# A change to a kernel

A Trainium2 kernel in raw Bass. Each change is traced through the code before it is run; then its result is given, and at the end why.

## The inputs

The reference program's inputs, by name, type and shape:

~~~text
x: float32 [3125, 256]
src: int32 [53125]
dst: int32 [53125]
L0_gnn_w: float32 [1]
L0_gnn_W1: float32 [64, 256]
L0_gnn_W2: float32 [32, 64]
L0_gnn_W3: float32 [256, 32]
L0_mix_Wq: float32 [256, 256]
L0_mix_Wkv: float32 [512, 256]
L0_mix_Wproj: float32 [256, 256]
L0_mix_bproj: float32 [256]
L0_ffn_router_w: float32 [8, 256]
L0_ffn_w1: float32 [8, 256, 256]
L0_ffn_b1: float32 [8, 256]
L0_ffn_w2: float32 [8, 256, 256]
L0_ffn_b2: float32 [8, 256]
~~~

## The kernel

This version passes the check below. Parts that the changes do not touch are left out, as marked.

~~~python
from contextlib import ExitStack
import concourse.bass as bass
import concourse.mybir as mybir
from concourse.alu_op_type import AluOpType as ALU
F32, F16, BF16 = mybir.dt.float32, mybir.dt.float16, mybir.dt.bfloat16
I32, U32 = mybir.dt.int32, mybir.dt.uint32
ACT = mybir.ActivationFunctionType
AX_X = mybir.AxisListType.X
N, D = 3125, 256
NE = 53125
TP = 125
NT = N // TP
J = 5
G = NT // J
EC = NE // TP
P = 128
BT = 18
ST = NT * BT
H1, H2 = 64, 32
NX = 8
HD = 32
EPS = 1e-5
PU = 5
BATCHES = EC // PU
OB = 4
HALF = (EC + 1) // 2
MAGIC = 12582912.0
CA, CB = 3 * TP, 2 * TP
SPAN = [(0, CA), (CA, CA + CB)]
NOWHERE = 600.0
SPILL_BANKS = [(0, 7), (7, 13), (13, 19), (19, 25)]
assert EC % PU == 0 and BATCHES % OB == 1 and NT % 2 == 1 and ST <= 512
def build(nc, a, out):
    ztab = nc.dram_tensor("ztab", (N, 3 * H1), BF16, kind="Internal").ap()
    with ExitStack() as ctx:
        def sb(name, shape, dt=F32):
            return ctx.enter_context(nc.sbuf_tensor(name, shape, dt))
        def sem(name):
            return ctx.enter_context(nc.semaphore(name))
        bank = [ctx.enter_context(nc.psum_tensor(f"bank{i}", [P, 512], F32)) for i in range(8)]
        m0, m1, h0, h1, y0, y1, agg_ps, lg_ps = bank
        yslot = [b[0:TP, 0:D] for b in (y0, y1)]
        hbank = (m0, m1, h0)
        c0, c1 = h1, lg_ps
        by_token = [c0[0:TP, 0:D], c0[0:TP, D:2 * D], c1[0:TP, 0:D], c1[0:TP, D:2 * D], c0[0:TP, 0:D]]
        xb = sb("xb", [TP, NT, D])
        z = sb("z", [TP, NT, H1])
        class Region:
            def __init__(self, name, words):
                self.t, self.at, self.words = sb(name, [P, words]), 0, words
            def restart(self):
                self.at = 0
                return self
            def take(self, rows, n, dt=F32):
                words = n if dt in (F32, I32) else (n + 1) // 2
                v = self.t[0:rows, self.at:self.at + words]
                self.at += words
                assert self.at <= self.words
                return v if dt == F32 else v.bitcast(dt)[:, 0:n]
        r = Region("region_xn", NT * D)
        xnT_all = r.take(P, NT * 2 * TP)
        r.restart()
        tT = r.take(P, 2 * J * TP).rearrange("p (k n) -> p k n", k=2)
        hT = r.take(P, 4 * J * TP).rearrange("p (s f n) -> p s f n", s=2, f=2)
        h1T = r.take(H1, J * TP)
        h2T = r.take(H2, J * TP)
        combT = r.take(NX, J * TP)
        r = Region("region_buckets", NT * EC + 1)
        flat_boh = r.take(TP, NT * EC, F16)
        flat_cnt = r.take(TP, NT * EC, F16)
        boh = flat_boh.rearrange("p (b c) -> p b c", b=NT)
        cnt = flat_cnt.rearrange("p (b c) -> p b c", b=NT)
        r.restart()
        moh = r.take(TP, OB * PU * ST, F16).rearrange("p (b u n) -> p b u n", b=OB, u=PU)
        eqh = r.take(TP, OB * P * PU, F16).rearrange("p (b n u) -> p b n u", b=OB, u=PU)
        soh1 = r.take(TP, OB * P * PU, F16).rearrange("p (b u n) -> p b u n", b=OB, u=PU)
        soh2 = r.take(TP, OB * P * PU, F16).rearrange("p (b n u) -> p b n u", b=OB, u=PU)
        r.restart()
        x2 = r.take(TP, J * D).rearrange("p (j d) -> p j d", j=J)
        tk = r.take(TP, J * D).rearrange("p (j d) -> p j d", j=J)
        acc = r.take(TP, J * D).rearrange("p (j d) -> p j d", j=J)
        mctx = r.take(P, 2 * P).rearrange("p (c n) -> p c n", c=2)
        eq = r.take(P, 4 * TP).rearrange("p (s n) -> p s n", s=2)
        qp = r.take(P, 4 * TP).rearrange("p (s n) -> p s n", s=2)
        den = r.take(P, 4 * TP).rearrange("p (s n) -> p s n", s=2)
        qn = r.take(P, 4 * TP).rearrange("p (s n) -> p s n", s=2)
        hs = r.take(TP, J * H1).rearrange("p (j h) -> p j h", j=J)
        noh = r.take(P, 2 * TP * BT, BF16).rearrange("p (s n c) -> p s n c", s=2, c=BT)
        r = Region("region_rows", J * BT * 3 * H1 // 2)
        prod = r.take(TP, NT * HALF).rearrange("p (b c) -> p b c", b=NT)
        xn = r.take(TP, 2 * D).rearrange("p (s d) -> p s d", s=2)
        kb = r.take(TP, 2 * D).rearrange("p (s d) -> p s d", s=2)
        vb = r.take(TP, 2 * D).rearrange("p (s d) -> p s d", s=2)
        ek = r.take(TP, 2 * D).rearrange("p (s d) -> p s d", s=2)
        r.restart()
        spill_rows = r.take(TP, 3 * H1, BF16).rearrange("p (s h) -> p s h", s=3)
        spill_rhs = r.take(TP, 3 * NT * H1, BF16).rearrange("p (s b h) -> p s b h", s=3, b=NT)
        spill_oh = r.take(TP, TP, BF16)
        spill_in = r.take(TP, NT, BF16)
        spill_dst = r.take(TP, 1, I32)
        r.restart()
        rows = r.take(P, J * BT * 3 * H1, BF16).rearrange("p (r s h) -> p r s h", r=J * BT, s=3)
        r = Region("region_w1", NX * 2 * D)
        zparts = r.take(TP, NT * 3 * H1, BF16).rearrange("p (t s h) -> p t s h", t=NT, s=3)
        zrest = r.take(TP, NT * H1).rearrange("p (t h) -> p t h", t=NT)
        r.restart()
        w1 = r.take(P, NX * 2 * D).rearrange("p (e k f) -> p e k f", e=NX, k=2)
        r = Region("region_w2", NX * 2 * D)
        src = r.take(TP, EC, I32)
        dst = r.take(TP, EC, I32)
        rnd = r.take(TP, EC)
        tile_of = r.take(TP, EC, F16)
        local = r.take(TP, EC)
        val1 = r.take(TP, EC)
# ... lines 115 to 117 left out
        place_row = r.take(TP, EC, F16)
        spilled = r.take(TP, EC)
        place_col = odd
        spill_tile = pos
        r.restart()
        w2 = r.take(P, NX * 2 * D).rearrange("p (e k f) -> p e k f", e=NX, k=2)
        xnT = sb("xnT", [P, 2, 2, TP])
        wq = sb("wq", [P, 2, D])
        wkv = sb("wkv", [P, 2, 2 * D])
        wp = sb("wp", [P, 2, D])
        w1g = sb("w1g", [P, 2, H1])
        w2g = sb("w2g", [H1, H2])
        w3g = sb("w3g", [H2, D])
        rw = sb("rw", [P, 2, NX])
        b1 = sb("b1", [P, NX, 2])
        b2 = sb("b2", [NX, D])
        bp = sb("bp", [1, D])
        wself = sb("wself", [TP, 1])
        ident = sb("ident", [P, P])
        before = sb("before", [TP, TP])
        ones = sb("ones", [TP, TP])
        same_head = sb("same_head", [P, P])
        zeros = sb("zeros", [P, 512], BF16)
# ... lines 141 to 171 left out
        ex = sb("ex", [TP, J, NX])
        exs = sb("exs", [TP, J])
        pw = sb("pw", [TP, J, 2])
        pws = sb("pws", [TP, J])
        pick = sb("pick", [TP, 2, J, NX])
        comb = sb("comb", [TP, J, NX])
        edges_in, gnn_in, mix_in, ffn_in, wx_in = map(sem, ("edges_in", "gnn_in", "mix_in", "ffn_in", "wx_in"))
        x_in = [sem(f"x_in{g}") for g in range(G)]
        pool_set, pool_step, dve_step, act_step = map(sem, ("pool_set", "pool_step", "dve_step", "act_step"))
        stats_done, std_done, shift_done, xn_done = map(sem, ("stats_done", "std_done", "shift_done", "xn_done"))
        t1_ready, t1_copied, z_ready, z_copied = map(sem, ("t1_ready", "t1_copied", "z_ready", "z_copied"))
        zpart0_done, zrest_done, zpart1_done, zparts_done, ztab_stored = map(sem, (
            "zpart0_done", "zrest_done", "zpart1_done", "zparts_done", "ztab_stored"))
        counts_ready, totals_ready, eqh_ready, moh_ready, oh_ready, oh2_ready, oh_used, placed, slots_done = map(sem, (
            "counts_ready", "totals_ready", "eqh_ready", "moh_ready", "oh_ready", "oh2_ready", "oh_used", "placed", "slots_done"))
        spill_known, spill_landed, spill_ready, spill_summed, spill_total, spill_added, values_free = map(sem, (
            "spill_known", "spill_landed", "spill_ready", "spill_summed", "spill_total", "spill_added",
            "values_free"))
        spill_step, stats2_done = map(sem, ("spill_step", "stats2_done"))
        xnT_kept, xn_added, kv_ready, kv_read, ek_done, k_done, ctx_used = map(sem, (
            "xnT_kept", "xn_added", "kv_ready", "kv_read", "ek_done", "k_done", "ctx_used"))
        ctx_ready, ctx_masked, mout_ready, mout_done = map(sem, (
            "ctx_ready", "ctx_masked", "mout_ready", "mout_done"))
        q_ready, eq_done, qp_done, den_ready, den_read, den_inv, qn_done, mix_ready, mix_added = map(sem, (
            "q_ready", "eq_done", "qp_done", "den_ready", "den_read", "den_inv", "qn_done", "mix_ready",
            "mix_added"))
        landed = [sem(f"landed{j}") for j in range(J)]
        noh_ready, bucket_used = map(sem, ("noh_ready", "bucket_used"))
        hs_done, g1_ready, g1_done, g2_ready, g2_done, g3_ready, x2_done = map(sem, (
            "hs_done", "g1_ready", "g1_done", "g2_ready", "g2_done", "g3_ready", "x2_done"))
        var2_done, std2_done, tk_done, t3_ready, tT_done = map(sem, (
            "var2_done", "std2_done", "tk_done", "t3_ready", "tT_done"))
        lg_ready, top_done, ex_done, comb_done, ct_ready, ct_done, b2_ready, acc_set = map(sem, (
            "lg_ready", "top_done", "ex_done", "comb_done", "ct_ready", "ct_done", "b2_ready", "acc_set"))
        h_ready, h_done, y_ready, y_read, stored = map(sem, ("h_ready", "h_done", "y_ready", "y_read", "stored"))
        dst_copied = sem("dst_copied")
        passed = sem("passed")
        def tile(x, t):
            return x[:, bass.ds(t, 1), :].rearrange("p a d -> p (a d)")
        def columns(v, n, w):
            return v[:, bass.ds(n * PU, PU)].rearrange("p (a u) -> p a u", a=1).to_broadcast([TP, w, PU])
        block = ctx.enter_context(nc.Block())
        @block.sync
        def _(sp):
            sp.sem_inc(stored, 16)
            sp.dma_start(src, a["src"].rearrange("(p c) -> p c", p=TP)).then_inc(edges_in, 16)
            sp.dma_start(dst, a["dst"].rearrange("(p c) -> p c", p=TP)).then_inc(edges_in, 16)
            for g in range(G):
                sp.dma_start(xb[:, g * J:(g + 1) * J, :],
                             a["x"].rearrange("(g t p) d -> g p t d", p=TP, g=G)[g]).then_inc(x_in[g], 16)
            sp.dma_start(w1g[:], a["W1T"].rearrange("(k p) h -> p k h", p=P)).then_inc(gnn_in, 16)
            sp.dma_start(wself[:], a["w"].rearrange("(a b) -> a b", a=1).to_broadcast([TP, 1])).then_inc(gnn_in, 16)
            sp.dma_start(w2g[:], a["W2T"]).then_inc(gnn_in, 16)
            sp.dma_start(w3g[:], a["W3T"]).then_inc(gnn_in, 16)
            sp.dma_start(wkv[:], a["WkvT"].rearrange("(k p) h -> p k h", p=P)).then_inc(mix_in, 16)
            sp.dma_start(wq[:], a["WqT"].rearrange("(k p) h -> p k h", p=P)).then_inc(mix_in, 16)
            sp.dma_start(wp[:], a["WpT"].rearrange("(k p) h -> p k h", p=P)).then_inc(mix_in, 16)
            sp.dma_start(bp[:], a["bp"].rearrange("(a d) -> a d", a=1)).then_inc(mix_in, 16)
            sp.dma_start(rw[:], a["rT"].rearrange("(k p) h -> p k h", p=P)).then_inc(ffn_in, 16)
            sp.dma_start(b1[:], a["b1T"].rearrange("p (e k) -> p e k", e=NX)).then_inc(ffn_in, 16)
            sp.dma_start(b2[:], a["b2"]).then_inc(ffn_in, 16)
            sp.wait_ge(zparts_done, 1)
            sp.dma_start(ztab.rearrange("(t p) h -> p t h", p=TP),
                         zparts.rearrange("p t s h -> p t (s h)")).then_inc(ztab_stored, 16)
            sp.wait_ge(ztab_stored, 16)
            sp.dma_start(w1, a["w1"].rearrange("e (k p) f -> p e k f", p=P)).then_inc(wx_in, 16)
            sp.wait_ge(values_free, 1)
            sp.dma_start(w2, a["w2"].rearrange("e (k p) f -> p e k f", p=P)).then_inc(wx_in, 16)
            with sp.Fori(0, G) as i:
                sp.wait_ge(y_read, (i + 1) * NX * J + 2)
                sp.dma_start(out.rearrange("(g j p) d -> g p j d", p=TP, j=J)[bass.ds(i, 1), :, :, :]
                             .rearrange("g p j d -> p (g j) d"), acc).then_inc(stored, 16)
                sp.wait_ge(stored, (i + 2) * 16)
                sp.sem_inc(passed, 1)
        @block.gpsimd
        def _(pool):
            nc.gpsimd.memset(ident[:], 0.0).then_inc(pool_step, 1)
            nc.gpsimd.memset(before[:], 1.0).then_inc(pool_step, 1)
            nc.gpsimd.memset(same_head[:], 1.0).then_inc(pool_step, 1)
# ... lines 251 to 276 left out
            def attention_in(t, s):
                pool.wait_ge(xn_done, t + 1)
                pool.sem_inc(passed, 1)
                nc.gpsimd.tensor_tensor(tile(xb, t), tile(xb, t), xn[:, s, :], ALU.add).then_inc(xn_added, 1)
                pool.wait_ge(t1_copied, t + 3)
                nc.gpsimd.tensor_copy(xnT_all[:, bass.ds(t * (2 * TP), 2 * TP)],
                                      xnT[:, s, :, :].rearrange("p k n -> p (k n)")).then_inc(xnT_kept, 1)
                pool.wait_ge(ek_done, t + 1)
                nc.gpsimd.tensor_tensor(kb[:, s, :], kb[:, s, :], ek[:, s, :], ALU.add).then_inc(k_done, 1)
# ... lines 286 to 289 left out
            def second_value(n, b):
                pool.wait_ge(eqh_ready, n + 1)
                pool.sem_inc(passed, 1)
                nc.gpsimd.tensor_tensor(soh2[:, b, :, :], eqh[:, b, :, :], columns(val2, n, P), ALU.mult
                                        ).then_inc(oh2_ready, 1)
# ... lines 295 to 326 left out
        def _(act):
# ... lines 328 to 331 left out
            def normalize(t, s):
                act.wait_ge(xn_added, t + 1)
                nc.scalar.activation(xn[:, s, :], tile(xb, t), ACT.Identity, scale=rstd[:, bass.ds(t, 1)],
                                     bias=shift[:, bass.ds(t, 1)]).then_inc(xn_done, 1)
            def copy_transposed(t, s):
                act.wait_ge(t1_ready, t + 1)
                act.wait_ge(kv_ready, t + 1)
                act.wait_ge(xnT_kept, t + 1)
                nc.scalar.copy(xnT[:, s, :, :], (m0, m1)[s][:, 0:CB].rearrange("p (k n) -> p k n", k=2)
                               ).then_inc(t1_copied, 1)
            def copy_z(t, s):
                act.wait_ge(z_ready, t + 1)
                nc.scalar.copy(tile(z, t), (h0, h1)[s][0:TP, 0:H1]).then_inc(z_copied, 1)
            def k_and_v(t, s):
                kv = (y0, y1)[s]
# ... lines 347 to 349 left out
                nc.scalar.activation(kb[:, s, :], kv[0:TP, 0:D], ACT.Relu)
                nc.scalar.copy(vb[:, s, :], kv[0:TP, D:2 * D]).then_inc(kv_read, 1)
                act.wait_ge(act_step, t + 1)
                nc.scalar.activation(ek[:, s, :], ek[:, s, :], ACT.Exp, scale=-1.0).then_inc(ek_done, 1)
# ... lines 354 to 359 left out
            def step(t, s):
                copy_transposed(t + 1, 1 - s)
                normalize(t + 2, s)
                copy_z(t, s)
                k_and_v(t, s)
# ... lines 365 to 373 left out
            act.wait_ge(z_copied, NT + 2)
            nc.scalar.copy(zparts[:, :, 0, :], z[:]).then_inc(zpart0_done, 1)
            def first_value(n, b):
                act.wait_ge(eqh_ready, n + 1)
                for u in range(PU):
                    last = nc.scalar.activation(soh1[:, b, u, :], eqh[:, b, :, u], ACT.Copy,
                                                scale=val1[:, bass.ds(n * PU + u, 1)])
                last.then_inc(oh_ready, 1)
            with act.Fori(0, BATCHES // OB // 2) as i:
                for b in range(OB):
                    first_value(i * OB + b, b)
            act.wait_ge(zrest_done, 1)
            nc.scalar.copy(zparts[:, :, 1, :], zrest).then_inc(zpart1_done, 1)
            with act.Fori(BATCHES // OB // 2, BATCHES // OB) as i:
                for b in range(OB):
                    first_value(i * OB + b, b)
            first_value(BATCHES - 1, 0)
            for c in range(2):
                act.wait_ge(mout_ready, c + 1)
                nc.scalar.copy(mout[:, c, :], (m0, m1)[c][:, 0:D]).then_inc(mout_done, 1)
            def q_half(t, s):
                act.wait_ge(q_ready, t + 1)
                act.wait_ge(qp_done, t + 1)
                nc.scalar.activation(eq[:, s, :], (m0, m1)[s][:, 0:CB], ACT.Relu, scale=-1.0).then_inc(act_step, 1)
                act.wait_ge(act_step, t + (NT + 1))
                nc.scalar.activation(eq[:, s, :], eq[:, s, :], ACT.Exp, scale=-1.0).then_inc(eq_done, 1)
            with act.Fori(0, NT // 2) as i:
                for s in range(2):
                    q_half(i * 2 + s, s)
            q_half(NT - 1, 0)
            def relu_g1(g):
                act.wait_ge(g1_ready, g + 1)
                nc.scalar.activation(h1T[:, 0:CA], c0[0:H1, 0:CA], ACT.Relu)
                nc.scalar.activation(h1T[:, CA:CA + CB], c1[0:H1, 0:CB], ACT.Relu).then_inc(g1_done, 1)
            def relu_g2(g):
                act.wait_ge(g2_ready, g + 1)
                nc.scalar.activation(h2T[:, 0:CA], c0[0:H2, 0:CA], ACT.Relu)
                nc.scalar.activation(h2T[:, CA:CA + CB], c1[0:H2, 0:CB], ACT.Relu).then_inc(g2_done, 1)
            def token_scale(g):
                act.wait_ge(var2_done, g + 1)
                nc.scalar.activation(std2[:], mv2[:, :, 1], ACT.Sqrt, bias=epsc[:]).then_inc(std2_done, 1)
            def copy_tokens(g):
                for k, (pa, pb) in enumerate(((c0, c1), (y0, y1))):
                    act.wait_ge(t3_ready, g * 2 + (k + 1))
                    nc.scalar.copy(tT[:, k, 0:CA], pa[:, 0:CA])
                    last = nc.scalar.copy(tT[:, k, CA:CA + CB], pb[:, 0:CB])
                last.then_inc(tT_done, 1)
            relu_g1(0)
            relu_g2(0)
            token_scale(0)
            copy_tokens(0)
            def group(i, following):
                def gelu(e):
                    act.wait_ge(y_ready, i * (NX * J) + max(e, 1) * J)
                    for f in range(2):
                        for v, (lo, hi) in enumerate(SPAN):
                            n = 4 * e + 2 * f + v
                            act.wait_ge(h_ready, i * (4 * NX) + (n + 1))
                            nc.scalar.activation(hT[:, e % 2, f, lo:hi], hbank[n % 3][:, 0:hi - lo], ACT.Gelu,
                                                 bias=b1[:, e, f:f + 1]).then_inc(h_done, 1)
                act.wait_ge(top_done, i + 1)
                nc.scalar.activation(ex[:], ex[:], ACT.Exp).then_inc(ex_done, 1)
                gelu(0)
                gelu(1)
                act.wait_ge(ct_ready, i + 1)
                nc.scalar.copy(combT[:, 0:CA], c0[0:NX, 0:CA])
                nc.scalar.copy(combT[:, CA:CA + CB], c1[0:NX, 0:CB]).then_inc(ct_done, 1)
                for e in range(2, NX):
                    gelu(e)
                    if following is not None and e == 6:
                        relu_g1(following)
                        relu_g2(following)
                if following is not None:
                    token_scale(following)
                    copy_tokens(following)
            with act.Fori(0, G - 1) as i:
# ... lines 450 to 452 left out
        def _(dve):
            step = [0]
            def link(ins):
                step[0] += 1
                ins.then_inc(dve_step, 1)
                dve.wait_ge(dve_step, step[0])
            dve.wait_ge(edges_in, 32)
            link(nc.vector.tensor_scalar(rnd, src, 1.0 / TP, 0.5 / TP - 0.5, ALU.mult, ALU.add))
            link(nc.vector.tensor_scalar(tile_of, rnd, MAGIC, -MAGIC, ALU.add, ALU.add))
# ... lines 462 to 485 left out
            nc.vector.tensor_tensor(edges_of[:, 1:NT], end[:, 1:NT], end[:, 0:NT - 1],
                                    ALU.subtract).then_inc(counts_ready, 1)
            dve.wait_ge(totals_ready, 1)
            above, total = agg_ps[0:TP, 0:NT], agg_ps[0:TP, NT:2 * NT]
# ... lines 490 to 522 left out
            dve.wait_ge(zpart0_done, 1)
            nc.vector.tensor_tensor(zrest, z[:], zparts[:, :, 0, :], ALU.subtract).then_inc(zrest_done, 1)
            with dve.Fori(5, 12) as i:
                for b in range(OB):
                    place(i * OB + b, b)
            dve.wait_ge(gnn_in, 64)
            nc.vector.tensor_scalar(z[:], z[:], wself[:, 0:1], None, ALU.mult)
            dve.wait_ge(zpart1_done, 1)
            nc.vector.tensor_tensor(zparts[:, :, 2, :], zrest, zparts[:, :, 1, :],
                                    ALU.subtract).then_inc(zparts_done, 1)
            with dve.Fori(12, BATCHES // OB) as i:
                for b in range(OB):
                    place(i * OB + b, b)
            place(BATCHES - 1, 0)
            dve.wait_ge(placed, 1)
            got1, got2 = h0[:, 0:ST], h1[:, 0:ST]
            link(nc.vector.tensor_scalar(slot_odd[:], got2, float(P), None, ALU.is_ge))
# ... lines 540 to 542 left out
            with dve.If(dve.value_load(spill[0:1, 0:1], min_val=0, max_val=1) > 0):
# ... lines 544 to 557 left out
                for (b0, b1_), ps in zip(SPILL_BANKS, (m0, m1, y0, y1)):
                    last = nc.vector.tensor_tensor(
                        z[:, b0:b1_, :], z[:, b0:b1_, :],
                        ps[0:TP, 0:(b1_ - b0) * H1].rearrange("p (b h) -> p b h", h=H1), ALU.add)
                last.then_inc(spill_added, 1)
                dve.wait_ge(spill_added, 1)
            dve.sem_inc(values_free, 1)
            dve.wait_ge(ctx_ready, 1)
            for c in range(2):
                nc.vector.tensor_tensor(mctx[:, c, :], lg_ps[:, c * P:(c + 1) * P], same_head[:], ALU.mult)
            link(nc.vector.tensor_copy(ksum[:], lg_ps[:, 2 * P:2 * P + 2]))
            for c in range(2):
                last = nc.vector.tensor_scalar(ksb[:, c, :], same_head[:], ksum[:, c:c + 1], None, ALU.mult)
            last.then_inc(ctx_masked, 1)
            def q_whole(t, s):
                dve.wait_ge(eq_done, t + 1)
                dve.wait_ge(qn_done, t + 1)
                nc.vector.scalar_tensor_tensor(qp[:, s, :], (m0, m1)[s][:, 0:CB], 0.0, eq[:, s, :],
                                               ALU.max, ALU.add).then_inc(qp_done, 1)
            def divide(t, s):
                dve.wait_ge(den_ready, t + 3)
                dve.wait_ge(mix_ready, t + 1)
                nc.vector.tensor_scalar(den[:, s, :], (h0, h1)[s][:, 0:CB], 1e-6, None, ALU.max).then_inc(den_read, 1)
                dve.wait_ge(den_read, t + 3)
                nc.vector.reciprocal(den[:, s, :], den[:, s, :]).then_inc(den_inv, 1)
                dve.wait_ge(den_inv, t + 1)
                nc.vector.tensor_tensor(qn[:, s, :], den[:, s, :], qp[:, s, :], ALU.mult).then_inc(qn_done, 1)
            def mix_add(t, s):
                dve.wait_ge(mix_ready, t + 3)
                nc.vector.tensor_tensor(tile(xb, t), tile(xb, t), yslot[s], ALU.add).then_inc(mix_added, 1)
            def q_step(t, s):
                q_whole(t + 1, 1 - s)
                divide(t, s)
                mix_add(t - 1, 1 - s)
# ... lines 592 to 606 left out
            def node_onehots(g, j):
                dve.wait_ge(bucket_used, g * J + J + max(j - 1, 0))
                dve.sem_inc(passed, 1)
                sources = slot_src[:, bass.ds(g * (J * BT) + j * BT, BT)]
                nc.vector.tensor_tensor(noh[:, j % 2, :, :], iota_node[:],
                                        sources.rearrange("p (a c) -> p a c", a=1).to_broadcast([P, TP, BT]),
                                        ALU.is_equal).then_inc(noh_ready, 1)
# ... lines 614 to 618 left out
            def chain(ins):
                count[0] += 1
                ins.then_inc(dve_step, 1)
                dve.wait_ge(dve_step, count[1] * CHAIN + (link0 + count[0]))
            def add_self(g):
                dve.wait_ge(bucket_used, g * J + 2 * J)
                dve.sem_inc(passed, 1)
                nc.vector.tensor_tensor(hs, z[:, bass.ds(g * J, J), :],
                                        agg_ps[0:TP, 0:J * H1].rearrange("p (j h) -> p j h", j=J),
                                        ALU.add).then_inc(hs_done, 1)
            def add_graph(g, tiles):
                for j in tiles:
                    dve.wait_ge(g3_ready, g * J + (2, 2, 4, 4, 5)[j])
                    nc.vector.scalar_tensor_tensor(x2[:, j, :], by_token[j], 0.0, tile(xb, g * J + j),
                                                   ALU.max, ALU.add).then_inc(x2_done, 1)
                for j in tiles:
                    dve.wait_ge(x2_done, g * J + (j + 1))
                    last = nc.vector.bn_stats(stats2[:, j, :], x2[:, j, :]).then_inc(stats2_done, 1)
            def variance(g):
                dve.wait_ge(stats2_done, g * J + J)
                dve.sem_inc(passed, 1)
                for j in range(J):
                    last = nc.vector.bn_aggr(mv2[:, j, :], stats2[:, j, :])
                last.then_inc(var2_done, 1)
            def normalize_tokens(g):
                dve.wait_ge(std2_done, g + 1)
                chain(nc.vector.reciprocal(rstd2[:], std2[:]))
                chain(nc.vector.scalar_tensor_tensor(shift2[:], mv2[:, :, 0], -1.0, rstd2[:], ALU.mult, ALU.mult))
                for j in range(J):
                    last = nc.vector.tensor_scalar(tk[:, j, :], x2[:, j, :], rstd2[:, j:j + 1], shift2[:, j:j + 1],
                                                   ALU.mult, ALU.add)
                last.then_inc(tk_done, 1)
            add_self(0)
            add_graph(0, range(J))
            variance(0)
            normalize_tokens(0)
            link0, count[0] = link0 + count[0], 0
            dve.sem_inc(y_read, 2)
            def group(i, following):
                count[:] = [0, i]
                dve.wait_ge(y_read, i * (NX * J) + 2)
                dve.wait_ge(lg_ready, i + 1)
                chain(nc.vector.tensor_copy(lg[:].rearrange("p j x -> p (j x)"), c0[0:TP, 0:J * NX]))
                dve.sem_inc(passed, 1)
                for j in range(J):
                    last = nc.vector.max(top[:, j, :], lg[:, j, :])
                chain(last)
                dve.sem_inc(passed, 1)
                for j in range(J):
                    nc.vector.max_index(top_at[:, j, :], top[:, j, :], lg[:, j, :])
                nc.vector.tensor_tensor(ex[:], top[:], top[:, :, 0:1].to_broadcast([TP, J, NX]),
                                        ALU.subtract).then_inc(top_done, 1)
                dve.wait_ge(top_done, i + 1)
                chain(nc.vector.tensor_copy(top_atf[:], top_at[:]))
# ... lines 673 to 693 left out
                dve.wait_ge(stored, i * 16 + 16)
                dve.wait_ge(tk_done, i + 1)
                chain(nc.vector.tensor_tensor(acc, x2, tk, ALU.add))
                for j in range(J):
# ... lines 698 to 700 left out
                def add_expert(e, tiles):
                    for j in tiles:
                        q = e * J + j
                        dve.wait_ge(y_ready, i * (NX * J) + (q + J + 1))
                        if e > 0:
                            dve.wait_ge(y_read, i * (NX * J) + (q - J + 3))
                        nc.vector.scalar_tensor_tensor(acc[:, j, :], yslot[q % 2], comb[:, j, e:e + 1], acc[:, j, :],
                                                       ALU.mult, ALU.add).then_inc(y_read, 1)
                if following is None:
                    for e in range(NX):
# ... lines 711 to 714 left out
                for e in range(NX - 1):
                    add_expert(e, range(J))
                    if e + 2 < J:
                        node_onehots(following, e + 2)
                    if e == 4:
                        add_self(following)
                    if e == 5:
                        add_graph(following, range(4))
                add_graph(following, [4])
                variance(following)
                add_expert(NX - 1, range(2))
                normalize_tokens(following)
                add_expert(NX - 1, range(2, J))
                assert count[0] == CHAIN, count[0]
            with dve.Fori(0, G - 1) as i:
                group(i, i + 1)
            group(G - 1, None)
        @block.tensor
        def _(pe):
            def zero(ps, start):
                w = ps.shape[-1]
                return nc.tensor.matmul(ps, zeros[:, 0:ps.shape[0]], zeros[:, 0:w], start=start, stop=not start,
                                        skip_group_check=True)
            pe.sem_inc(oh_used, OB)
# ... lines 739 to 747 left out
            def transpose(t, s):
                pe.wait_ge(xn_done, t + 1)
                pe.wait_ge(t1_copied, t + 1)
                for k in range(2):
                    last = nc.tensor.transpose((m0, m1)[s][:, k * TP:(k + 1) * TP],
                                               xn[:, s, k * P:(k + 1) * P], ident[0:TP, 0:TP])
                last.then_inc(t1_ready, 1)
# ... lines 755 to 775 left out
            def step(t, s):
                transpose(t + 1, 1 - s)
                z_k_v(t, s)
                context(t - 1, 1 - s)
            transpose(0, 0)
            transpose(1, 1)
            pe.wait_ge(gnn_in, 64)
            pe.wait_ge(mix_in, 64)
            z_k_v(0, 0)
            with pe.Fori(0, 2) as i:
# ... lines 786 to 817 left out
            zero(got[0], False)
            zero(got[1], False).then_inc(placed, 1)
            pe.wait_ge(kv_read, NT + 2)
            pe.wait_ge(spill_known, 1)
# ... lines 822 to 843 left out
            def queries(t, s):
                pe.wait_ge(qp_done, t + 1)
                for c in range(2):
                    for k in range(2):
                        last = nc.tensor.matmul((m0, m1)[s][:, c * TP:(c + 1) * TP], wq[:, k, c * P:(c + 1) * P],
                                                xnT_all[:, bass.ds(t * (2 * TP) + k * TP, TP)],
                                                start=(k == 0), stop=(k == 1))
                last.then_inc(q_ready, 1)
            def denominators(t, s):
                pe.wait_ge(qp_done, t + 3)
                pe.wait_ge(den_read, t + 1)
                for c in range(2):
                    last = nc.tensor.matmul((h0, h1)[s][:, c * TP:(c + 1) * TP], ksb[:, c, :],
                                            qp[:, s, c * TP:(c + 1) * TP], start=True, stop=True)
                last.then_inc(den_ready, 1)
            def attend(t, s):
                pe.wait_ge(qn_done, t + 3)
                pe.wait_ge(mix_added, t + 1)
                nc.tensor.matmul(yslot[s], ones[0:1, 0:TP], bp[:], start=True, stop=False)
                for c in range(2):
                    last = nc.tensor.matmul(yslot[s], qn[:, s, c * TP:(c + 1) * TP], mout[:, c, :],
                                            start=False, stop=(c == 1))
                last.then_inc(mix_ready, 1)
            def q_step(t, s):
                queries(t + 2, s)
                denominators(t + 1, 1 - s)
                attend(t, s)
# ... lines 871 to 891 left out
            def graph1(g):
                pe.wait_ge(hs_done, g + 1)
                pe.sem_inc(passed, 1)
                for j in range(J):
                    ps = c0[0:H1, j * TP:(j + 1) * TP] if j < 3 else c1[0:H1, (j - 3) * TP:(j - 2) * TP]
                    last = nc.tensor.transpose(ps, hs[:, j, :], ident[0:TP, 0:TP])
                last.then_inc(g1_ready, 1)
            def graph2(g):
                pe.wait_ge(g1_done, g + 1)
                pe.sem_inc(passed, 1)
                for (lo, hi), ps in zip(SPAN, (c0, c1)):
                    last = nc.tensor.matmul(ps[0:H2, 0:hi - lo], w2g[:], h1T[:, lo:hi], start=True, stop=True)
                last.then_inc(g2_ready, 1)
            def graph3(g, tiles):
                pe.wait_ge(g2_done, g + 1)
                for j in tiles:
                    if j == 4:
                        pe.wait_ge(x2_done, g * J + 2)
                    nc.tensor.matmul(by_token[j], h2T[:, j * TP:(j + 1) * TP], w3g[:],
                                     start=True, stop=True).then_inc(g3_ready, 1)
            def transpose_tokens(g):
                pe.wait_ge(tk_done, g + 1)
                for k, (pa, pb) in enumerate(((c0, c1), (y0, y1))):
                    if k == 1:
                        pe.wait_ge(y_read, g * (NX * J) + 2)
                    for j in range(J):
                        ps = pa[:, j * TP:(j + 1) * TP] if j < 3 else pb[:, (j - 3) * TP:(j - 2) * TP]
                        last = nc.tensor.transpose(ps, tk[:, j, k * P:(k + 1) * P], ident[0:TP, 0:TP])
                    last.then_inc(t3_ready, 1)
            pe.wait_ge(mix_added, NT + 2)
            graph1(0)
            graph2(0)
            graph3(0, range(J))
            transpose_tokens(0)
            pe.wait_ge(wx_in, 32)
            pe.wait_ge(ffn_in, 48)
            pe.sem_inc(h_done, 3)
            pe.sem_inc(y_ready, J)
            def group(i, following):
                pe.wait_ge(tT_done, i + 1)
                for j in range(J):
                    for k in range(2):
                        last = nc.tensor.matmul(c0[0:TP, j * NX:(j + 1) * NX], tT[:, k, j * TP:(j + 1) * TP],
                                                rw[:, k, :], start=(k == 0), stop=(k == 1))
                last.then_inc(lg_ready, 1)
                def first_layer(e):
                    for f in range(2):
                        for v, (lo, hi) in enumerate(SPAN):
                            n = 4 * e + 2 * f + v
                            pe.wait_ge(h_done, i * (4 * NX) + max(n + 1, 3))
                            for k in range(2):
                                last = nc.tensor.matmul(hbank[n % 3][:, 0:hi - lo], w1[:, e, k, f * P:(f + 1) * P],
                                                        tT[:, k, lo:hi], start=(k == 0), stop=(k == 1))
                            last.then_inc(h_ready, 1)
                def second_layer(e):
                    pe.wait_ge(h_done, i * (4 * NX) + (4 * e + 7))
                    for j in range(J):
                        q = e * J + j
                        pe.wait_ge(y_read, i * (NX * J) + (q + 1))
                        for f in range(2):
                            last = nc.tensor.matmul(yslot[q % 2], hT[:, e % 2, f, j * TP:(j + 1) * TP],
                                                    w2[:, e, f, :], start=(f == 0), stop=(f == 1))
                        last.then_inc(y_ready, 1)
                first_layer(0)
                first_layer(1)
                pe.wait_ge(comb_done, i + 1)
                for j in range(J):
                    ps = c0[0:NX, j * TP:(j + 1) * TP] if j < 3 else c1[0:NX, (j - 3) * TP:(j - 2) * TP]
                    last = nc.tensor.transpose(ps, comb[:, j, :], ident[0:TP, 0:TP])
                last.then_inc(ct_ready, 1)
                pe.wait_ge(ct_done, i + 1)
                for j in range(J):
                    if j == 4:
                        pe.wait_ge(acc_set, i * J + 2)
                    nc.tensor.matmul(by_token[j], combT[:, j * TP:(j + 1) * TP], b2[:],
                                     start=True, stop=True).then_inc(b2_ready, 1)
                for e in range(NX):
                    if 1 <= e < NX - 1:
                        first_layer(e + 1)
                    if following is None:
                        second_layer(e)
                        continue
                    if e < J:
                        sum_bucket(following, e)
                    if e == 5:
                        graph1(following)
                    if e == 6:
                        graph3(following, range(4))
                    second_layer(e)
                    if e == 5:
                        graph2(following)
                    if e == 6:
                        graph3(following, [4])
                if following is not None:
                    transpose_tokens(following)
# ... lines 987 to 989 left out
CHAIN = 15
def kernel(**inputs):
# ... lines 992 to 1005 left out
    a = {k: nc.dram_tensor(f"in_{k}", v.shape, mybir.dt.from_np(v.dtype), kind="ExternalInput").ap()
         for k, v in arrays.items()}
    out = nc.dram_tensor("out", (N, D), F32, kind="ExternalOutput").ap()
# ... lines 1009 to 1012 left out
~~~

## The check

Each version is built for the chip and then run in the instruction-level simulator with its race detector on. The run must end, and the outputs must be finite and agree with the reference within bounds. A version can fail by a data race, a semaphore race, a deadlock, NaN or inf, wrong values, a read of memory that it has not written, or a refusal by the build. The simulator fills memory that was never written with NaN and refuses most reads of bytes that still belong to an earlier tile.

## Change 1, to the kernel above

~~~diff
--- before.py
+++ after.py
@@ -3,6 +3,7 @@
 import concourse.mybir as mybir
 from concourse.alu_op_type import AluOpType as ALU
 F32, F16, BF16 = mybir.dt.float32, mybir.dt.float16, mybir.dt.bfloat16
+F32R = mybir.dt.float32r
 I32, U32 = mybir.dt.int32, mybir.dt.uint32
 ACT = mybir.ActivationFunctionType
 AX_X = mybir.AxisListType.X
@@ -27,6 +28,9 @@
 MAGIC = 12582912.0
 CA, CB = 3 * TP, 2 * TP
 SPAN = [(0, CA), (CA, CA + CB)]
+WR = J * TP + 1
+SPAN_R = [(0, 314), (314, WR)]
+NEW = 4
 NOWHERE = 600.0
 SPILL_BANKS = [(0, 7), (7, 13), (13, 19), (19, 25)]
 assert EC % PU == 0 and BATCHES % OB == 1 and NT % 2 == 1 and ST <= 512
@@ -47,10 +51,16 @@
         z = sb("z", [TP, NT, H1])
         class Region:
             def __init__(self, name, words):
-                self.t, self.at, self.words = sb(name, [P, words]), 0, words
+                with nc.sbuf_tensor(name, [P, words], F32) as first:
+                    self.t, self.at, self.words = first, 0, words
+                self.rounded = sb(name + "_r", [P, words], F32R)
             def restart(self):
                 self.at = 0
                 return self
+            def take_rounded(self, rows, n):
+                self.at += n
+                assert self.at <= self.words
+                return self.rounded[0:rows, self.at - n:self.at]
             def take(self, rows, n, dt=F32):
                 words = n if dt in (F32, I32) else (n + 1) // 2
                 v = self.t[0:rows, self.at:self.at + words]
@@ -60,11 +70,13 @@
         r = Region("region_xn", NT * D)
         xnT_all = r.take(P, NT * 2 * TP)
         r.restart()
-        tT = r.take(P, 2 * J * TP).rearrange("p (k n) -> p k n", k=2)
+        t_hi = r.take_rounded(P, 2 * WR).rearrange("p (k n) -> p k n", k=2)
+        t_lo = r.take_rounded(P, 2 * WR).rearrange("p (k n) -> p k n", k=2)
         hT = r.take(P, 4 * J * TP).rearrange("p (s f n) -> p s f n", s=2, f=2)
         h1T = r.take(H1, J * TP)
         h2T = r.take(H2, J * TP)
-        combT = r.take(NX, J * TP)
+        combT = h1T[0:NX, :]
+        lgT = h2T[0:NX, :]
         r = Region("region_buckets", NT * EC + 1)
         flat_boh = r.take(TP, NT * EC, F16)
         flat_cnt = r.take(TP, NT * EC, F16)
@@ -79,12 +91,14 @@
         x2 = r.take(TP, J * D).rearrange("p (j d) -> p j d", j=J)
         tk = r.take(TP, J * D).rearrange("p (j d) -> p j d", j=J)
         acc = r.take(TP, J * D).rearrange("p (j d) -> p j d", j=J)
-        mctx = r.take(P, 2 * P).rearrange("p (c n) -> p c n", c=2)
         eq = r.take(P, 4 * TP).rearrange("p (s n) -> p s n", s=2)
         qp = r.take(P, 4 * TP).rearrange("p (s n) -> p s n", s=2)
-        den = r.take(P, 4 * TP).rearrange("p (s n) -> p s n", s=2)
+        den = r.take(P, 4 * TP)
+        mctx = den[:, 0:2 * P].rearrange("p (c n) -> p c n", c=2)
+        den = den.rearrange("p (s n) -> p s n", s=2)
         qn = r.take(P, 4 * TP).rearrange("p (s n) -> p s n", s=2)
         hs = r.take(TP, J * H1).rearrange("p (j h) -> p j h", j=J)
+        w1_hi_b = r.take_rounded(P, (NX - NEW) * 2 * D).rearrange("p (e k f) -> p e k f", e=NX - NEW, k=2)
         noh = r.take(P, 2 * TP * BT, BF16).rearrange("p (s n c) -> p s n c", s=2, c=BT)
         r = Region("region_rows", J * BT * 3 * H1 // 2)
         prod = r.take(TP, NT * HALF).rearrange("p (b c) -> p b c", b=NT)
@@ -105,6 +119,8 @@
         zrest = r.take(TP, NT * H1).rearrange("p (t h) -> p t h", t=NT)
         r.restart()
         w1 = r.take(P, NX * 2 * D).rearrange("p (e k f) -> p e k f", e=NX, k=2)
+        r.restart()
+        w1_lo = r.take_rounded(P, NX * 2 * D).rearrange("p (e k f) -> p e k f", e=NX, k=2)
         r = Region("region_w2", NX * 2 * D)
         src = r.take(TP, EC, I32)
         dst = r.take(TP, EC, I32)
@@ -121,6 +137,9 @@
         spill_tile = pos
         r.restart()
         w2 = r.take(P, NX * 2 * D).rearrange("p (e k f) -> p e k f", e=NX, k=2)
+        w1_hi_a = sb("w1_hi_a", [P, NEW, 2, D], F32R)
+        rw_hi = sb("rw_hi", [P, 2, NX], F32R)
+        rw_lo = sb("rw_lo", [P, 2, NX], F32R)
         xnT = sb("xnT", [P, 2, 2, TP])
         wq = sb("wq", [P, 2, D])
         wkv = sb("wkv", [P, 2, 2 * D])
@@ -188,6 +207,8 @@
             "spill_known", "spill_landed", "spill_ready", "spill_summed", "spill_total", "spill_added",
             "values_free"))
         spill_step, stats2_done = map(sem, ("spill_step", "stats2_done"))
+        w1_in, w1_hi_done, w1_lo_done, t_hi_done, t_lo_done, lgT_ready, lgT_done, pad_set = map(sem, (
+            "w1_in", "w1_hi_done", "w1_lo_done", "t_hi_done", "t_lo_done", "lgT_ready", "lgT_done", "pad_set"))
         xnT_kept, xn_added, kv_ready, kv_read, ek_done, k_done, ctx_used = map(sem, (
             "xnT_kept", "xn_added", "kv_ready", "kv_read", "ek_done", "k_done", "ctx_used"))
         ctx_ready, ctx_masked, mout_ready, mout_done = map(sem, (
@@ -199,8 +220,8 @@
         noh_ready, bucket_used = map(sem, ("noh_ready", "bucket_used"))
         hs_done, g1_ready, g1_done, g2_ready, g2_done, g3_ready, x2_done = map(sem, (
             "hs_done", "g1_ready", "g1_done", "g2_ready", "g2_done", "g3_ready", "x2_done"))
-        var2_done, std2_done, tk_done, t3_ready, tT_done = map(sem, (
-            "var2_done", "std2_done", "tk_done", "t3_ready", "tT_done"))
+        var2_done, std2_done, tk_done, t3_ready = map(sem, (
+            "var2_done", "std2_done", "tk_done", "t3_ready"))
         lg_ready, top_done, ex_done, comb_done, ct_ready, ct_done, b2_ready, acc_set = map(sem, (
             "lg_ready", "top_done", "ex_done", "comb_done", "ct_ready", "ct_done", "b2_ready", "acc_set"))
         h_ready, h_done, y_ready, y_read, stored = map(sem, ("h_ready", "h_done", "y_ready", "y_read", "stored"))
@@ -210,6 +231,8 @@
             return x[:, bass.ds(t, 1), :].rearrange("p a d -> p (a d)")
         def columns(v, n, w):
             return v[:, bass.ds(n * PU, PU)].rearrange("p (a u) -> p a u", a=1).to_broadcast([TP, w, PU])
+        def w1_hi(e):
+            return w1_hi_a[:, e, :, :] if e < NEW else w1_hi_b[:, e - NEW, :, :]
         block = ctx.enter_context(nc.Block())
         @block.sync
         def _(sp):
@@ -234,7 +257,7 @@
             sp.dma_start(ztab.rearrange("(t p) h -> p t h", p=TP),
                          zparts.rearrange("p t s h -> p t (s h)")).then_inc(ztab_stored, 16)
             sp.wait_ge(ztab_stored, 16)
-            sp.dma_start(w1, a["w1"].rearrange("e (k p) f -> p e k f", p=P)).then_inc(wx_in, 16)
+            sp.dma_start(w1, a["w1"].rearrange("e (k p) f -> p e k f", p=P)).then_inc(w1_in, 16)
             sp.wait_ge(values_free, 1)
             sp.dma_start(w2, a["w2"].rearrange("e (k p) f -> p e k f", p=P)).then_inc(wx_in, 16)
             with sp.Fori(0, G) as i:
@@ -388,6 +411,12 @@
                 for b in range(OB):
                     first_value(i * OB + b, b)
             first_value(BATCHES - 1, 0)
+            act.wait_ge(w1_in, 16)
+            act.wait_ge(ffn_in, 48)
+            act.wait_ge(placed, 1)
+            nc.scalar.copy(rw_hi[:], rw[:]).then_inc(w1_hi_done, 1)
+            for e in range(NX):
+                nc.scalar.copy(w1_hi(e), w1[:, e, :, :]).then_inc(w1_hi_done, 1)
             for c in range(2):
                 act.wait_ge(mout_ready, c + 1)
                 nc.scalar.copy(mout[:, c, :], (m0, m1)[c][:, 0:D]).then_inc(mout_done, 1)
@@ -415,25 +444,30 @@
             def copy_tokens(g):
                 for k, (pa, pb) in enumerate(((c0, c1), (y0, y1))):
                     act.wait_ge(t3_ready, g * 2 + (k + 1))
-                    nc.scalar.copy(tT[:, k, 0:CA], pa[:, 0:CA])
-                    last = nc.scalar.copy(tT[:, k, CA:CA + CB], pb[:, 0:CB])
-                last.then_inc(tT_done, 1)
+                    for (lo, hi), ps in zip(SPAN, (pa, pb)):
+                        nc.scalar.copy(t_hi[:, k, lo:hi], ps[:, 0:hi - lo]).then_inc(t_hi_done, 1)
             relu_g1(0)
             relu_g2(0)
             token_scale(0)
             copy_tokens(0)
             def group(i, following):
-                def gelu(e):
+                def gelu(e, halves=range(2)):
                     act.wait_ge(y_ready, i * (NX * J) + max(e, 1) * J)
-                    for f in range(2):
-                        for v, (lo, hi) in enumerate(SPAN):
-                            n = 4 * e + 2 * f + v
+                    for f in halves:
+                        for v, (lo, hi) in enumerate(SPAN_R):
+                            n, hi = 4 * e + 2 * f + v, min(hi, J * TP)
                             act.wait_ge(h_ready, i * (4 * NX) + (n + 1))
                             nc.scalar.activation(hT[:, e % 2, f, lo:hi], hbank[n % 3][:, 0:hi - lo], ACT.Gelu,
                                                  bias=b1[:, e, f:f + 1]).then_inc(h_done, 1)
+                act.wait_ge(lgT_ready, i + 1)
+                for (lo, hi), ps in zip(SPAN_R, (c0, c1)):
+                    hi = min(hi, J * TP)
+                    last = nc.scalar.copy(lgT[:, lo:hi], ps[0:NX, 0:hi - lo])
+                last.then_inc(lgT_done, 1)
+                gelu(0, [0])
                 act.wait_ge(top_done, i + 1)
                 nc.scalar.activation(ex[:], ex[:], ACT.Exp).then_inc(ex_done, 1)
-                gelu(0)
+                gelu(0, [1])
                 gelu(1)
                 act.wait_ge(ct_ready, i + 1)
                 nc.scalar.copy(combT[:, 0:CA], c0[0:NX, 0:CA])
@@ -569,6 +603,13 @@
             for c in range(2):
                 last = nc.vector.tensor_scalar(ksb[:, c, :], same_head[:], ksum[:, c:c + 1], None, ALU.mult)
             last.then_inc(ctx_masked, 1)
+            dve.wait_ge(w1_hi_done, NX + 1)
+            dve.wait_ge(w1_in, 16)
+            dve.wait_ge(ffn_in, 48)
+            nc.vector.tensor_tensor(rw_lo[:], rw[:], rw_hi[:].bitcast(F32), ALU.subtract)
+            for e in range(NX):
+                last = nc.vector.tensor_tensor(w1_lo[:, e, :, :], w1[:, e, :, :], w1_hi(e).bitcast(F32), ALU.subtract)
+            last.then_inc(w1_lo_done, 1)
             def q_whole(t, s):
                 dve.wait_ge(eq_done, t + 1)
                 dve.wait_ge(qn_done, t + 1)
@@ -648,10 +689,21 @@
                     last = nc.vector.tensor_scalar(tk[:, j, :], x2[:, j, :], rstd2[:, j:j + 1], shift2[:, j:j + 1],
                                                    ALU.mult, ALU.add)
                 last.then_inc(tk_done, 1)
+            def low_tokens(g):
+                for k, (pa, pb) in enumerate(((c0, c1), (y0, y1))):
+                    for v, ((lo, hi), ps) in enumerate(zip(SPAN, (pa, pb))):
+                        dve.wait_ge(t_hi_done, g * 4 + (k * 2 + v + 1))
+                        last = nc.vector.tensor_tensor(t_lo[:, k, lo:hi], ps[:, 0:hi - lo],
+                                                       t_hi[:, k, lo:hi].bitcast(F32), ALU.subtract)
+                last.then_inc(t_lo_done, 1)
             add_self(0)
+            nc.vector.tensor_copy(t_hi[:, :, WR - 1:WR], zeros[:, 0:2].rearrange("p (k a) -> p k a", a=1))
+            nc.vector.tensor_copy(t_lo[:, :, WR - 1:WR], zeros[:, 0:2].rearrange("p (k a) -> p k a", a=1)
+                                  ).then_inc(pad_set, 1)
             add_graph(0, range(J))
             variance(0)
             normalize_tokens(0)
+            low_tokens(0)
             link0, count[0] = link0 + count[0], 0
             dve.sem_inc(y_read, 2)
             def group(i, following):
@@ -725,6 +777,7 @@
                 add_expert(NX - 1, range(2))
                 normalize_tokens(following)
                 add_expert(NX - 1, range(2, J))
+                low_tokens(following)
                 assert count[0] == CHAIN, count[0]
             with dve.Fori(0, G - 1) as i:
                 group(i, i + 1)
@@ -925,24 +978,28 @@
             transpose_tokens(0)
             pe.wait_ge(wx_in, 32)
             pe.wait_ge(ffn_in, 48)
+            pe.wait_ge(w1_lo_done, 1)
+            pe.wait_ge(pad_set, 1)
             pe.sem_inc(h_done, 3)
             pe.sem_inc(y_ready, J)
             def group(i, following):
-                pe.wait_ge(tT_done, i + 1)
-                for j in range(J):
-                    for k in range(2):
-                        last = nc.tensor.matmul(c0[0:TP, j * NX:(j + 1) * NX], tT[:, k, j * TP:(j + 1) * TP],
-                                                rw[:, k, :], start=(k == 0), stop=(k == 1))
-                last.then_inc(lg_ready, 1)
-                def first_layer(e):
-                    for f in range(2):
-                        for v, (lo, hi) in enumerate(SPAN):
+                def product(ps, hi_lo, lo, hi):
+                    steps = [(k, w, t) for k in range(2) for w, t in ((0, t_hi), (0, t_lo), (1, t_hi))]
+                    for n, (k, w, t) in enumerate(steps):
+                        last = nc.tensor.matmul(ps, hi_lo[w][:, k, :], t[:, k, lo:hi],
+                                                start=(n == 0), stop=(n == len(steps) - 1))
+                    return last
+                pe.wait_ge(t_lo_done, i + 1)
+                for (lo, hi), ps in zip(SPAN_R, (c0, c1)):
+                    last = product(ps[0:NX, 0:hi - lo], (rw_hi[:], rw_lo[:]), lo, hi)
+                last.then_inc(lgT_ready, 1)
+                def first_layer(e, halves=range(2)):
+                    for f in halves:
+                        parts = [w[:, :, f * P:(f + 1) * P] for w in (w1_hi(e), w1_lo[:, e, :, :])]
+                        for v, (lo, hi) in enumerate(SPAN_R):
                             n = 4 * e + 2 * f + v
                             pe.wait_ge(h_done, i * (4 * NX) + max(n + 1, 3))
-                            for k in range(2):
-                                last = nc.tensor.matmul(hbank[n % 3][:, 0:hi - lo], w1[:, e, k, f * P:(f + 1) * P],
-                                                        tT[:, k, lo:hi], start=(k == 0), stop=(k == 1))
-                            last.then_inc(h_ready, 1)
+                            product(hbank[n % 3][:, 0:hi - lo], parts, lo, hi).then_inc(h_ready, 1)
                 def second_layer(e):
                     pe.wait_ge(h_done, i * (4 * NX) + (4 * e + 7))
                     for j in range(J):
@@ -952,7 +1009,13 @@
                             last = nc.tensor.matmul(yslot[q % 2], hT[:, e % 2, f, j * TP:(j + 1) * TP],
                                                     w2[:, e, f, :], start=(f == 0), stop=(f == 1))
                         last.then_inc(y_ready, 1)
-                first_layer(0)
+                first_layer(0, [0])
+                pe.wait_ge(lgT_done, i + 1)
+                for j in range(J):
+                    last = nc.tensor.transpose(c0[0:TP, j * NX:(j + 1) * NX], lgT[:, j * TP:(j + 1) * TP],
+                                               ident[0:NX, 0:NX])
+                last.then_inc(lg_ready, 1)
+                first_layer(0, [1])
                 first_layer(1)
                 pe.wait_ge(comb_done, i + 1)
                 for j in range(J):
~~~

### Trace

1. Hunks in order.
 - Adds `F32R`, `WR` = 626, `SPAN_R` = (0,314),(314,626), `NEW` = 4.
 - `Region`: the F32 tensor is opened and closed, and a second F32R tensor `name_r` of the same size is opened; `take_rounded` is added.
 - region_xn: `tT` becomes `t_hi`, `t_lo`; `combT` and `lgT` become views of `h1T`, `h2T`.
 - region_buckets: `mctx` lies in `den`; `w1_hi_b` is added before `noh`.
 - region_w1: `w1_lo` lies over `w1`. New tensors: `w1_hi_a`, `rw_hi`, `rw_lo`.
 - Semaphores: eight new ones, `tT_done` removed. Helper `w1_hi(e)`.
 - SP: the `w1` load increments `w1_in` instead of `wx_in`.
 - ACT: `rw_hi` and `w1_hi` copies; `copy_tokens` writes `t_hi`; `gelu` in halves; `lgT` copy.
 - DVE: `rw_lo`, `w1_lo`, pads, `low_tokens`.
 - PE: waits on `w1_lo_done` and `pad_set`; three-product matmuls into c0, c1 and hbank; transposes of `lgT`.

2. Region sizes. region_xn: 1252 + 1252 + 2500 + 625 + 625 = 6254 words against 6400. region_buckets: 3·1280 + 4·500 + 320 + 2048 + 2250 = 10458 against 10626. `mctx` needs 256 of the 500 words of `den`. region_w1: 8·512 = 4096, exactly its size. All the asserts in the takes hold. Outside the regions `w1_hi_a` adds 8192 bytes per partition, and `rw_hi` and `rw_lo` add 128. Several tensors are in left-out lines, so no total can be formed.

3. Does `w1_hi_b` overwrite something live? It holds words 6160 to 8208. In the one-hot layout `soh1` is 5780 to 7060 and `soh2` is 7060 to 8340, both read by PE. ACT does `act.wait_ge(placed, 1)`, and `placed` is on `zero(got[1], False)`, the last of those matmuls. PE matmuls complete in program order, so the reads are over, and Pool's `soh2` writes came before them. Clean.

4. `noh` moves to 8208 to 10458. DVE writes it after waiting `placed`, and `soh2` up to 8340 is dead then. The old `cnt` words were last used in the counting phase (partly left out), before the one-hots.

5. `mctx` inside `den`: `divide(0)` waits `den_ready` at 3. The wait of `t + 3` against one increment per tile implies a seed of two, in left-out lines. PE issues `denominators(0)` after the `mout` matmuls that read `mctx`, and completes in order. No overlap follows.

6. Splitting the weights. ACT waits `w1_in` 16, `ffn_in` 48 and `placed` 1, then makes 1 + 8 = 9 increments of `w1_hi_done`. DVE waits `NX + 1` = 9. `w1_lo[:, e]` has the same bytes as `w1[:, e]`; each element is read and written at its own place, and ACT has finished reading `w1`. ACT and DVE both write F32R outputs into the rounded tensors. The `w1_in` value of 16 comes from one DMA with 16, so it is met.

7. Padding. Column 625 of `t_hi` and `t_lo` is written from `zeros` before `pad_set`; the token copies cover 0:375 and 375:625. Are those bytes still `xnT_all` for a PE query? DVE has already waited for the mixing results of the last tile, which follow every query in PE order. The moving sizes are 314 and 312, both within one bank. `gelu` reads 314 and 311 columns.

8. Token handshake. For g = 0, ACT raises `t_hi_done` to 1, 2, 3, 4 in the order c0, c1, y0, y1, and DVE waits for the same numbers, then reads the same bank. DVE on c0 runs beside ACT on c1, different banks. `t_lo_done` reaches 1, and PE waits `i + 1`. For g = 4, the waits are 17 to 20 and 5. In the loop, transposes to y0 and y1 wait for `y_read` at g·40 + 2, which DVE reaches before `low_tokens(following)`. No cycle.

9. Logits, group 0. PE writes c0 and c1 and raises `lgT_ready`, then n = 0, 1 with `h_done` 3. ACT copies `lgT`, raises `lgT_done`, then runs `gelu(0, [0])`, taking `h_done` to 5. PE transposes `lgT` to c0 and raises `lg_ready`, then n = 2 (needs 3) and n = 3 (needs 4). DVE gives `top_done`, ACT goes on with n = 2, 3. No cycle, and the c0 overwrite follows ACT's read. `lgT` over `h2T` is rewritten only after `g2_ready`, later in PE order; `combT` over `h1T` likewise after `g1_ready`.

10. The moved increment. Before the change two SP loads raised `wx_in`: `w1` by 16 and `w2` by 16, total 32. Now:
 `sp.dma_start(w1, ...).then_inc(w1_in, 16)`
 `sp.dma_start(w2, ...).then_inc(wx_in, 16)`
 Who waits on `wx_in`? The PE stream after `transpose_tokens(0)`, the first two lines shown as unchanged context in the PE hunks:
 `pe.wait_ge(wx_in, 32)`
 `pe.wait_ge(ffn_in, 48)`
 `pe.wait_ge(w1_lo_done, 1)`
 Could anything else supply 16? The `w2` load stands outside the `Fori` and runs once. No added line touches `wx_in`. The old total of the two printed loads was exactly the 32 waited for, so a hidden increment is not needed by the old version and none is printed. `wx_in` therefore stops at 16.

11. Consequence. PE stops before `pe.sem_inc(h_done, 3)` and before `group(0, ...)`. `lgT_ready` stays 0, so ACT stops at `act.wait_ge(lgT_ready, i + 1)` with i = 0. `lg_ready` stays 0, so DVE stops in `group` after `y_read` 2. SP stops at `sp.wait_ge(y_read, 42)`. Every engine with remaining work waits on PE.

12. Anything met earlier? A build refusal over the F32R operands or over space would come first. The sizes are even, both operands of each product are F32R, their producers write F32R, and the PSUM outputs are F32; the Trainium skill does not state further F32R rules for the operands of such products. The steps before the PE wait show no unordered access. The certain fault is the missing 16 on `wx_in`: the run is expected to hang there, with a build refusal the main alternative.

Verdict before the run: it deadlocks (chance of passing: 3 in 100).

### Result

The version deadlocked.

~~~text
DeadlockException: Deadlock detected!
simulate(): machine quiescent with 19 timeline(s) still parked — deadlock:
  Core 0: DVE waits for ACT, ACT waits for PE, PE waits for DVE.
  The program has branches, so an instruction said to be still to come may never run.
  Core 0: DVE is stuck at I-2500 (TensorTensor, kernel.py:696): t_hi_done (Sem148) is 2 and must be >= 3. ACT I-1185 (TensorCopy, kern
~~~

## Trying a fix

The message is cut inside DVE's line, where it names ACT's instruction. It puts DVE in `low_tokens(0)` with `t_hi_done` at 2 and 3 needed, so ACT has copied c0 and c1 but not y0. ACT's next copy waits for `t3_ready` 2. In `transpose_tokens(0)` PE reaches `k == 1` and waits for `y_read` 2. The only printed seed for that is `dve.sem_inc(y_read, 2)`, which stands after the added `low_tokens(0)`, so DVE waits for itself through ACT and PE. Step 8 checked later groups, not this one. The seed must come before DVE's wait; PE's `mix_added` wait already shows y0 and y1 free, so its gate can stay. Step 10 names a real fault further on: `w1` now feeds `w1_in`, so `wx_in` gets only 16 from `w2` against 32. That wait has to become 16; `w1_lo_done` covers `w1`.

~~~diff
--- before.py
+++ after.py
@@ -704,7 +704,7 @@
             variance(0)
             normalize_tokens(0)
+            dve.sem_inc(y_read, 2)
             low_tokens(0)
             link0, count[0] = link0 + count[0], 0
-            dve.sem_inc(y_read, 2)
             def group(i, following):
                 count[:] = [0, i]
@@ -977,5 +977,5 @@
             graph3(0, range(J))
             transpose_tokens(0)
-            pe.wait_ge(wx_in, 32)
+            pe.wait_ge(wx_in, 16)
             pe.wait_ge(ffn_in, 48)
             pe.wait_ge(w1_lo_done, 1)
~~~

With the seed first, PE fills y0 and y1, `t_hi_done` reaches 4 and `t_lo_done` reaches 1. PE's first expert write to y0 follows its `t_lo_done` wait, so the earlier seed does not expose DVE's reads. The `wx_in` wait equals the one remaining load. No space is added. The risk lies in what has not run yet: the split products, the logits handshake and the views over `h1T` and `h2T`. Their printed counts balance, so a pass is likely. Chance of passing: 80 in 100.

The patched version passed the check.

The run confirms both edits together, though neither was tested alone; the patched version was not run on a chip. It cures the fault and gives up no part of the change: the splitting and every gate stay. The first try's "Step 8 checked later groups, not this one" is too broad: step 8 counted `t_hi_done` for g = 0, and left out the `y_read` wait there. The printed code shows no other place to mend.

## Why change 1 failed

The rule comes from the code and the message: an engine cannot pass a wait that can be met only, here through two other engines, after an increment later in its own stream. Before the change nothing on DVE ahead of the seed needed the second half of the transposes. The second fault's rule: a wait for at least a count can be met only if the increments left to its semaphore add up to that count or more. Each engine has its own instruction stream, so a chip would hang too (not run).

The trace in hindsight. The outcome was reached by a wrong cause. Step 10's shortfall is real, and the patched version removes it, but PE never gets that far.

Step 8 decided the case. It took the `y_read` wait only "In the loop", and "No cycle" is false for g = 0. Its counts for g = 0 are false for the same reason: `t_hi_done` stops at 2, not 4, and `t_lo_done` never reaches 1.

Step 11 is false: "ACT stops at `act.wait_ge(lgT_ready, i + 1)`" (it stops at `t3_ready` 2), and "DVE stops in `group` after `y_read` 2" (it stops in `low_tokens(0)`, `y_read` 0). Its close, "Every engine with remaining work waits on PE", is false too: DVE waits for ACT, and PE itself waits for DVE.

Step 12's "expected to hang there" is false too. The passing run settles its F32R and space doubts for the build. Steps 4 and 5 leaned on left-out lines.

To carry over. When a change adds a wait ahead of an increment on the same engine, such as a seeding `sem_inc` in a prologue, follow the first trip through the other engines and check that none of them needs that increment to meet the new wait. When a load's increment moves to another semaphore, recount every wait on the old one.
